# A change to a kernel

A Trainium2 kernel in Tile. Each change is traced through the code before it is run; then its result is given, and at the end why.

## The inputs

From the reference program:

~~~python
kernel_name = 'mk_xattn_ffn_d2_seqx_r2_418c9f'
~~~

The reference program's inputs, by name, type and shape:

~~~text
x: float32 [8, 100, 512]
ctx_1024: float32 [8, 722, 512]
L0_xattn_q_w: float32 [512, 512]
L0_xattn_q_b: float32 [512]
L0_xattn_k_w: float32 [512, 512]
L0_xattn_k_b: float32 [512]
L0_xattn_v_w: float32 [512, 512]
L0_xattn_v_b: float32 [512]
L0_xattn_o_w: float32 [512, 512]
L0_xattn_o_b: float32 [512]
L0_ffn_gamma: float32 [512]
L0_ffn_beta: float32 [512]
L0_ffn_Wg: float32 [8, 512]
L0_ffn_bg: float32 [8]
L0_ffn_W1: float32 [8, 2048, 512]
L0_ffn_b1: float32 [8, 2048]
L0_ffn_W2: float32 [8, 512, 2048]
L0_ffn_b2: float32 [8, 512]
L1_xattn_ln_g: float32 [512]
L1_xattn_ln_b: float32 [512]
L1_xattn_Wq: float32 [512, 1024]
L1_xattn_Wkv: float32 [512, 2048]
L1_xattn_Wm: float32 [512, 1024]
L1_xattn_Wo: float32 [1024, 512]
L1_xattn_bo: float32 [512]
L1_ffn_w_router: float32 [8, 512]
L1_ffn_w_gate: float32 [8, 1024, 512]
L1_ffn_w_up: float32 [8, 1024, 512]
L1_ffn_w_down: float32 [8, 512, 1024]
L1_ffn_ln_gamma: float32 [512]
L1_ffn_ln_beta: float32 [512]
~~~

## The kernel

This version passes the check below. Parts that the changes do not touch are left out, as marked.

~~~python
from contextlib import ExitStack
import concourse.bass as bass
import concourse.tile as tile
from concourse import mybir
from concourse.masks import make_causal_mask, make_identity
from concourse._compat import with_exitstack
F32 = mybir.dt.float32
AF = mybir.ActivationFunctionType
ALU = mybir.AluOpType
AX = mybir.AxisListType
P = 128
D = 512
DC = D // P
B, T, S = 8, 100, 722
NT = B * T
HALF = NT // 2
NTILE = -(-NT // P)
NE = 8
F0, F1 = 2048, 1024
H0, H1 = 32, 64
INNER = 1024
IC = INNER // P
NSC = -(-S // P)
SLAST = S - (NSC - 1) * P
NK = T + S
NKH = NK // 2
EPS = 1e-5
CAP = 2 * P
LAST = NT - NT // P * P
class Weights:
    def __init__(self, nc, pool, pieces):
        self.nc, self.pool, self.pieces, self.tiles = nc, pool, pieces, []
    def load(self, n):
        while len(self.tiles) < min(n, len(self.pieces)):
            t = self.pool.tile([P, 4, 512], F32, tag="w", name=f"w{len(self.tiles)}")
            self.nc.sync.dma_start(out=t, in_=self.pieces[len(self.tiles)])
            self.tiles.append(t)
    def get(self, k, ahead=7):
        self.load(k + 1 + ahead)
        return self.tiles[k]
@with_exitstack
def two_layers(ctx: ExitStack, tc: tile.TileContext, a: dict, out: bass.AP):
    nc = tc.nc
    x_in = a["x"].rearrange("b t d -> (b t) d")
    y_out = out.rearrange("b t d -> (b t) d")
    rows = [min(P, NT - i * P) for i in range(NTILE)]
    const = ctx.enter_context(tc.tile_pool(name="const", bufs=1))
    wpool = ctx.enter_context(tc.tile_pool(name="weights", bufs=8))
    small = ctx.enter_context(tc.tile_pool(name="small", bufs=2))
    pieces = [a[n] for n in ("q_w", "k_w", "v_w", "o_w")]
    W_L0F = len(pieces)
    for e in range(NE):
        pieces += [a["W1"][e, g] for g in range(4)] + [a["W2"][e, g] for g in range(4)]
    W_L1A = len(pieces)
    pieces += [a["Wq"][g] for g in range(2)] + [a["Wkv"][g] for g in range(4)]
    pieces += [a["Wm"][g] for g in range(2)] + [a["Wo"][g] for g in range(2)]
    W_L1F = len(pieces)
    for e in range(NE):
        pieces += [a[n][e, g] for g in range(2) for n in ("w_gate", "w_up")]
        pieces += [a["w_down"][e, g] for g in range(2)]
    weights = Weights(nc, wpool, pieces)
    x = const.tile([P, NTILE, D], F32, name="x")
    nc.vector.memset(x[:, NTILE - 1, :], 0.0)
    for i in range(NTILE):
        nc.scalar.dma_start(out=x[: rows[i], i, :], in_=x_in[i * P : i * P + rows[i]])
    ident = const.tile([P, P], F32, name="ident")
    make_identity(nc, ident)
    ones = const.tile([1, P], F32, name="ones")
    nc.vector.memset(ones, 1.0)
    eps = const.tile([P, 1], F32, name="eps")
    nc.vector.memset(eps, EPS)
    eps2 = const.tile([P, 1], F32, name="eps2")
    nc.vector.memset(eps2, EPS * EPS)
    rank = const.tile([P, NE], F32, name="rank")
    for e in range(NE):
        nc.vector.memset(rank[:, e : e + 1], float(NE - e))
    def param(name, shape, pool=const):
        t = pool.tile(shape, F32, name=f"p_{name}")
        nc.scalar.dma_start(out=t, in_=a[name])
        return t
    gamma0, beta0 = param("gamma", [P, DC]), param("beta", [P, DC])
    wg0, bg0 = param("Wg", [P, DC, NE]), param("bg", [1, NE])
    b1 = param("b1", [P, NE, F0 // P])
    gamma1, beta1 = param("ln_g", [P, DC]), param("ln_b", [P, DC])
    wg1 = param("w_router", [P, DC, NE])
    def moments(src, name):
        st = small.tile([P, 6], F32, tag="st", name=f"st_{name}")
        nc.vector.bn_stats(st, src)
        mv = small.tile([P, 2], F32, tag="mv", name=f"mv_{name}")
        nc.vector.bn_aggr(mv, st)
        return mv
    def factors(mv, tag, twice=False):
        r = small.tile([P, 1], F32, tag=f"r{tag}", name=f"r{tag}")
        if twice:
            nc.scalar.activation(r, mv[:, 1:], AF.Sqrt, bias=eps2, scale=1.0 + EPS)
        else:
            nc.scalar.activation(r, mv[:, 1:], AF.Sqrt, bias=eps)
        nc.vector.reciprocal(r, r)
        t = small.tile([P, 1], F32, tag=f"t{tag}", name=f"t{tag}")
        nc.vector.scalar_tensor_tensor(t, mv[:, :1], -1.0, r, ALU.mult, ALU.mult)
        return r, t
    def scaled(dst, src, r, t):
        nc.vector.tensor_scalar(dst, src, r, t, ALU.mult, ALU.add)
    def broadcast(name, shape, pool):
        t = pool.tile(shape, F32, name=f"p_{name}")
        nc.scalar.dma_start(out=t, in_=a[name].partition_broadcast(P))
        return t
    def to_columns(dst, src, t0, w, psum, gamma=None, beta=None):
        ps = psum.tile([P, DC, P], F32, tag="tp", name="ps_tp")
        for dc in range(DC):
            nc.tensor.transpose(ps[:, dc, :w], src[:w, dc * P : (dc + 1) * P], ident[:w, :w])
        if gamma is None:
            nc.scalar.copy(dst[:, :, t0 : t0 + w], ps[:, :, :w])
            return
        for dc in range(DC):
            nc.scalar.activation(
                dst[:, dc, t0 : t0 + w], ps[:, dc, :w], AF.Identity,
                bias=beta[:, dc : dc + 1], scale=gamma[:, dc : dc + 1],
            )
    def router_logits(lg, i, xT, wg, bg, psum, tag):
        w, t0 = rows[i], i * P
        ps = psum.tile([P, NE], F32, tag=tag, name="ps_lg")
        for dc in range(DC):
            nc.tensor.matmul(
                ps[:w], xT[:, dc, t0 : t0 + w], wg[:, dc, :], start=dc == 0, stop=dc == DC - 1 and bg is None
            )
        if bg is not None:
            nc.tensor.matmul(ps[:w], ones[:, :w], bg, start=False, stop=True)
        nc.vector.tensor_copy(lg[:w, i, :], ps[:w])
    def over_experts(t):
        return t.unsqueeze(2).to_broadcast([P, NTILE, NE])
    def largest(v, pool, name):
        m = pool.tile([P, NTILE], F32, tag=f"m_{name}", name=f"m_{name}")
        nc.vector.tensor_reduce(m, v, AX.X, ALU.max)
        at = pool.tile([P, NTILE, NE], F32, tag=f"at_{name}", name=f"at_{name}")
        nc.vector.tensor_tensor(at, v, over_experts(m), ALU.is_equal)
        nc.vector.tensor_tensor(at, at, rank.unsqueeze(1).to_broadcast([P, NTILE, NE]), ALU.mult)
        first = pool.tile([P, NTILE], F32, tag="first", name=f"first_{name}")
        nc.vector.tensor_reduce(first, at, AX.X, ALU.max)
        nc.vector.tensor_tensor(at, at, over_experts(first), ALU.is_equal)
        return m, at
    def two_largest(v, below, pool, name):
        m1, at1 = largest(v, pool, f"{name}1")
        rest = pool.tile([P, NTILE, NE], F32, tag="rest", name=f"rest_{name}")
        nc.vector.scalar_tensor_tensor(rest, at1, below, v, ALU.mult, ALU.add)
        m2, at2 = largest(rest, pool, f"{name}2")
        return m1, at1, m2, at2
    upper = const.tile([P, P], F32, name="upper")
    nc.gpsimd.memset(upper, 1.0)
    nc.gpsimd.affine_select(upper, upper, [[1, P]], ALU.is_gt, 0.0, base=0, channel_multiplier=-1)
    every = const.tile([P, P], F32, name="every")
    nc.vector.memset(every, 1.0)
    base = const.tile([P, NE], F32, name="base")
    leap = const.tile([P, NE], F32, name="leap")
    for e in range(NE):
        nc.vector.memset(base[:, e : e + 1], float(e * CAP))
        nc.vector.memset(leap[:, e : e + 1], float((NE - e - 1) * CAP + e * (NT - CAP)))
    def row_of(e, r):
        return e * CAP + r if r < CAP else NE * CAP + e * (NT - CAP) + r - CAP
    dram = ctx.enter_context(tc.tile_pool(name="dram", bufs=1, space=bass.MemoryType.DRAM))
    sent = dram.tile([NE * NT, D], F32, name="sent")
    answers = dram.tile([NE * NT, D], F32, name="answers")
    def places(at1, at2, pool, psum, tag, name):
        sel = pool.tile([P, NTILE + 1, NE], F32, tag="sel", name=f"sel_{name}")
        nc.vector.memset(sel[:, NTILE - 1 :, :], 0.0)
        nc.vector.tensor_tensor(sel[:, : NTILE - 1, :], at1[:, : NTILE - 1, :], at2[:, : NTILE - 1, :], ALU.add)
        nc.vector.tensor_tensor(
            sel[:LAST, NTILE - 1, :], at1[:LAST, NTILE - 1, :], at2[:LAST, NTILE - 1, :], ALU.add
        )
        before = pool.tile([P, NTILE + 1, NE], F32, tag="before", name=f"before_{name}")
        nc.vector.memset(before[:, 0, :], 0.0)
        for i in range(NTILE):
            nc.vector.tensor_tensor(before[:, i + 1, :], before[:, i, :], sel[:, i, :], ALU.add)
        ps = psum.tile([P, NTILE + 1, NE], F32, tag=tag, name=f"ps_rank_{name}")
        nc.tensor.matmul(ps, every, before, start=True, stop=False)
        nc.tensor.matmul(ps, upper, sel, start=False, stop=True)
        most = pool.tile([P, 1], F32, tag="most", name=f"most_{name}")
        nc.vector.tensor_reduce(most, ps[:, NTILE, :], AX.X, ALU.max)
        more = pool.tile([P, 1], mybir.dt.int32, tag="more", name=f"more_{name}")
        nc.vector.tensor_scalar(more, most, float(CAP), None, ALU.is_gt)
        rank = pool.tile([P, NTILE, NE], F32, tag="rank", name=f"rank_{name}")
        over = pool.tile([P, NTILE, NE], F32, tag="over", name=f"over_{name}")
        nc.vector.scalar_tensor_tensor(
            over, ps[:, :NTILE, :], float(CAP), leap.unsqueeze(1).to_broadcast([P, NTILE, NE]), ALU.is_ge, ALU.mult
        )
        nc.vector.tensor_tensor(rank, ps[:, :NTILE, :], base.unsqueeze(1).to_broadcast([P, NTILE, NE]), ALU.add)
        nc.vector.tensor_tensor(rank, rank, over, ALU.add)
        out = []
        for k, at in enumerate((at1, at2)):
            pick = pool.tile([P, NTILE, NE], F32, tag="pick", name=f"pick{k}_{name}")
            nc.vector.tensor_tensor(pick, at, rank, ALU.mult)
            place = pool.tile([P, NTILE], F32, tag="place", name=f"place{k}_{name}")
            nc.vector.tensor_reduce(place, pick, AX.X, ALU.add)
            whole = pool.tile([P, NTILE], mybir.dt.int32, tag=f"whole{k}", name=f"whole{k}_{name}")
            nc.vector.tensor_copy(whole, place)
            out.append(whole)
        return out, more
    def send(xn, where, name):
        for i in range(NTILE):
            w = rows[i]
            for k in range(2):
                d = nc.gpsimd.indirect_dma_start(
                    out=sent, out_offset=bass.IndirectOffsetOnAxis(ap=where[k][:w, i : i + 1], axis=0),
                    in_=xn[:w, i, :], in_offset=None,
                )
                tc.declare_no_dep(d.ins, group=f"send_{name}", reason="places differ")
                tc.add_to_no_dep_group(f"send_{name}", d.ins)
    def fetch(dst, where, i, k):
        w = rows[i]
        nc.gpsimd.indirect_dma_start(
            out=dst[:w, :], out_offset=None,
            in_=answers, in_offset=bass.IndirectOffsetOnAxis(ap=where[k][:w, i : i + 1], axis=0),
        )
    def arrived(e, r0, n, pool, psum, gamma=None, beta=None):
        xg = pool.tile([P, CAP // P, D], F32, tag="xg", name="xg")
        xT = pool.tile([P, DC, CAP], F32, tag="xgT", name="xgT")
        for s in range(-(-n // P)):
            w = min(P, n - s * P)
            row = row_of(e, r0) + s * P
            nc.gpsimd.dma_start(out=xg[:w, s, :], in_=sent[row : row + w, :])
            to_columns(xT, xg[:, s, :], s * P, w, psum, gamma, beta)
        return xT
    def answer(e, r0, n, h, w2, nf, pool, psum, bias=None):
        tiles = [(s * P, min(P, n - s * P)) for s in range(-(-n // P))]
        pys = [psum.tile([P, D], F32, tag="y", name="ps_y") for _ in tiles]
        for g in range(nf // 4):
            w = w2(g)
            for py, (s0, n_) in zip(pys, tiles):
                for j in range(4):
                    f = 4 * g + j
                    nc.tensor.matmul(
                        py[:n_], h[:, f, s0 : s0 + n_], w[:, j, :], start=f == 0, stop=f == nf - 1
                    )
        for py, (s0, n_) in zip(pys, tiles):
            y = pool.tile([P, D], F32, tag="y", name="y")
            if bias is None:
                nc.vector.tensor_copy(y[:n_], py[:n_])
            else:
                nc.vector.tensor_tensor(y[:n_], py[:n_], bias[:n_], ALU.add)
            row = row_of(e, r0) + s0
            nc.gpsimd.dma_start(out=answers[row : row + n_, :], in_=y[:n_])
    def rest(more, work):
        v = nc.values_load(more[:1, :1], min_val=0, max_val=1)
        with tc.If(v > 0), tc.tile_pool(name="rest", bufs=2) as rp:
            def piece(w):
                t = rp.tile([P, 4, 512], F32, tag="r", name="wr")
                nc.sync.dma_start(out=t, in_=w)
                return t
            for e in range(NE):
                for r0 in range(CAP, NT, CAP):
                    work(e, r0, min(CAP, NT - r0), piece)
    def columns_part(dst, xT, w, h, c, psum, evict):
        ps = psum.tile([P, 512], F32, tag="tp", name="ps_col")
        cols = slice(h * HALF, (h + 1) * HALF)
        for dc in range(DC):
            nc.tensor.matmul(
                ps[:, :HALF], w[c // 4][:, dc, (c % 4) * P : (c % 4 + 1) * P], xT[:, dc, cols],
                start=dc == 0, stop=dc == DC - 1,
            )
        evict(dst[:, c, cols], ps[:, :HALF])
    f0 = ctx.enter_context(ExitStack())
    fp = f0.enter_context(tc.tile_pool(name="f0", bufs=1))
    with tc.tile_pool(name="a0", bufs=1) as ap, tc.tile_pool(name="a0w", bufs=3) as aw, tc.tile_pool(
        name="a0s", bufs=1, space=bass.MemoryType.PSUM
    ) as ps_s, tc.tile_pool(name="a0p", bufs=2, space=bass.MemoryType.PSUM) as ps:
        w_q = weights.get(0, 0)
        cT = ap.tile([P, DC, B, T], F32, name="cT")
        for dc, queue in enumerate((nc.gpsimd, nc.gpsimd, nc.sync, nc.sync)):
            queue.dma_start(out=cT[:, dc], in_=a["ctxT"][dc * P : (dc + 1) * P, :, :T])
        cTf = cT.rearrange("p c b t -> p c (b t)")
        w_k, w_v, w_o = (weights.get(k, 0) for k in range(1, 4))
        weights.load(8)
        q_b, k_b = param("q_b", [P, DC], ap), param("k_b", [P, DC], ap)
        v_b, o_b = broadcast("v_b", [P, D], ap), broadcast("o_b", [P, D], ap)
        nc.vector.tensor_scalar(q_b, q_b, H0**-0.5, None, ALU.mult)
        mask = ap.tile([T, T], F32, name="mask")
        make_causal_mask(nc, mask, -1e30)
        nil = ap.tile([P, 1024], F32, name="nil")
        nc.gpsimd.memset(nil, 0.0)
        for t in (sent, answers):
            for r0, r1 in ((0, NE * CAP), (NE * CAP, NE * NT)):
                flat = t[r0:r1].rearrange("(p r) d -> p (r d)", p=P)
                for k in range(0, (r1 - r0) // P * D, 1024):
                    n = min(1024, (r1 - r0) // P * D - k)
                    if t is sent or r0:
                        nc.sync.dma_start(out=flat[:, k : k + n], in_=nil[:, :n])
        xT = ap.tile([P, DC, NT], F32, name="xT0")
        for i in range(NTILE):
            xn = aw.tile([P, D], F32, tag="xn", name="xn0")
            scaled(xn, x[:, i, :], *factors(moments(x[:, i, :], "a0"), "a"))
            to_columns(xT, xn, i * P, rows[i], ps)
            nc.gpsimd.tensor_tensor(x[:, i, :], x[:, i, :], o_b, ALU.add)
        qT = ap.tile([P, DC, NT], F32, name="qT0")
        kT = ap.tile([P, DC, NT], F32, name="kT0")
        v = ap.tile([T, B, D], F32, name="v0")
        def columns(c, part):
            dst, src, w, bias, scale = ((qT, xT, w_q, q_b, H0**-0.5), (kT, cTf, w_k, k_b, 1.0))[part // 2]
            columns_part(
                dst, src, [w], part % 2, c, ps,
                lambda o, i: nc.scalar.activation(o, i, AF.Identity, bias=bias[:, c : c + 1], scale=scale),
            )
        def values0(b):
            pv = ps.tile([T, D], F32, tag="tp", name="ps_v0")
            for dc in range(DC):
                nc.tensor.matmul(pv, cT[:, dc, b, :], w_v[:, dc, :], start=dc == 0, stop=dc == DC - 1)
            nc.vector.tensor_tensor(v[:, b, :], pv, v_b[:T], ALU.add)
        def weighed0(c, b):
            sc = ps_s.tile([T, 4, 512], F32, tag="sc", name="ps_sc0")
# ... lines 309 to 312 left out
            pr = aw.tile([T, 4, T], F32, tag="pr", name="pr0")
            nc.vector.tensor_tensor(pr, sc[:, :, :T], mask.unsqueeze(1).to_broadcast([T, 4, T]), ALU.add)
            m = small.tile([T, 4], F32, tag="m0", name="m0")
            nc.vector.tensor_reduce(m, pr, AX.X, ALU.max, negate=True)
            s = small.tile([T, 4], F32, tag="s0", name="s0")
# ... lines 318 to 322 left out
            wide = aw.tile([T, 4, H0], F32, tag="wide", name="wide0")
            nc.gpsimd.tensor_copy(wide, s.unsqueeze(2).to_broadcast([T, 4, H0]))
            return pr, wide
        def turned0(pr):
            pt = ps.tile([T, 4, T], F32, tag="tp", name="ps_pt0")
            for j in range(4):
                nc.tensor.transpose(pt[:, j, :], pr[:, j, :], ident[:T, :T])
            prT = aw.tile([T, 4, T], F32, tag="prT", name="prT0")
            nc.vector.tensor_copy(prT, pt)
            return prT
        def attended0(c, b, prT, wide):
            po = ps.tile([P, 2, T], F32, tag="av", name="ps_av0")
            nc.tensor.transpose(po[:, 1, :], wide.rearrange("t j d -> t (j d)"), ident[:T, :T])
            for j in range(4):
                r = slice(j * H0, (j + 1) * H0)
                nc.tensor.matmul(
                    po[r, 0, :], v[:, b, c * P + j * H0 : c * P + (j + 1) * H0], prT[:, j, :], start=True, stop=True
                )
            over = small.tile([P, T], F32, tag="over", name="over0")
            nc.scalar.copy(over, po[:, 1, :])
            nc.vector.tensor_tensor(qT[:, c, b * T : (b + 1) * T], po[:, 0, :], over, ALU.mult)
# ... lines 344 to 346 left out
        prs, prTs = {}, {}
        for n in range(len(units) + 2):
            if n < len(units):
                c, b = units[n]
                if c == 0:
# ... lines 352 to 355 left out
            if 0 <= n - 2:
                attended0(*units[n - 2], prTs.pop(n - 2), prs.pop(n - 2)[1])
            if 0 <= n - 1 < len(units):
                prTs[n - 1] = turned0(prs[n - 1][0])
        xl = fp.tile([P, NTILE, D], F32, name="xl0")
        xT = fp.tile([P, DC, NT], F32, name="xTf0")
        pr = fp.tile([P, NTILE, NE], F32, name="lg0")
        nc.vector.memset(pr, 0.0)
        for i in range(NTILE):
            w, t0 = rows[i], i * P
            po = ps.tile([P, D], F32, tag="tp", name="ps_o0")
            for c in range(DC):
                nc.tensor.matmul(po[:w], qT[:, c, t0 : t0 + w], w_o[:, c, :], start=c == 0, stop=c == DC - 1)
            nc.vector.tensor_tensor(x[:w, i, :], po[:w], x[:w, i, :], ALU.add)
            mv = moments(x[:, i, :], "f0")
            scaled(xl[:, i, :], x[:, i, :], *factors(mv, "b", twice=True))
            r, t = factors(mv, "a")
            nc.vector.tensor_scalar(r, r, 1.0, None, ALU.add)
            nc.scalar.activation(x[:, i, :], x[:, i, :], AF.Identity, bias=t, scale=r)
            to_columns(xT, xl[:, i, :], t0, w, ps, gamma0, beta0)
            router_logits(pr, i, xT, wg0, bg0, ps, "av")
        m = small.tile([P, NTILE], F32, tag="mr", name="m_f0")
        nc.vector.tensor_reduce(m, pr, AX.X, ALU.max)
        nc.vector.tensor_tensor(pr, pr, over_experts(m), ALU.subtract)
        nc.scalar.activation(pr, pr, AF.Exp)
        s = small.tile([P, NTILE], F32, tag="sr", name="s_f0")
        nc.vector.tensor_reduce(s, pr, AX.X, ALU.add)
        nc.vector.reciprocal(s, s)
        nc.vector.tensor_tensor(pr, pr, over_experts(s), ALU.mult)
        m1, at1, m2, at2 = two_largest(pr, -4.0, fp, "f0")
        where, more = places(at1, at2, fp, ps, "av", "f0")
        send(xl, where, "f0")
        s = small.tile([P, NTILE], F32, tag="sr", name="s2_f0")
        nc.vector.scalar_tensor_tensor(s, m1, 1.0, m2, ALU.mult, ALU.add)
        nc.vector.tensor_scalar(s, s, 1e-8, None, ALU.add)
        nc.vector.reciprocal(s, s)
        nc.vector.tensor_tensor(m1, m1, s, ALU.mult)
        nc.vector.tensor_tensor(m2, m2, s, ALU.mult)
    with f0, tc.tile_pool(name="f0w", bufs=2) as fw, tc.tile_pool(
        name="f0p", bufs=2, space=bass.MemoryType.PSUM
    ) as ps:
        weights.load(W_L0F + 8)
        NF = F0 // P
        def expert0(e, r0, n, w1, w2):
            b2 = fw.tile([P, D], F32, tag="b2", name="b2")
            nc.gpsimd.dma_start(out=b2, in_=a["b2"][e].partition_broadcast(P))
            xg = arrived(e, r0, n, fw, ps, gamma0, beta0)
            h = fw.tile([P, NF, CAP], F32, tag="h", name="h0")
            for g in range(NF // 4):
                w = w1(g)
                for j in range(4):
                    f = 4 * g + j
                    ph = ps.tile([P, CAP], F32, tag="h", name="ps_h0")
                    for dc in range(DC):
                        nc.tensor.matmul(
                            ph[:, :n], w[:, dc, j * P : (j + 1) * P], xg[:, dc, :n],
                            start=dc == 0, stop=dc == DC - 1,
                        )
                    nc.scalar.activation(h[:, f, :n], ph[:, :n], AF.Gelu, bias=b1[:, e, f : f + 1])
            answer(e, r0, n, h, w2, NF, fw, ps, b2)
        for e in range(NE):
            k = W_L0F + 8 * e
            expert0(e, 0, CAP, lambda g: weights.get(k + g), lambda g: weights.get(k + 4 + g))
        rest(more, lambda e, r0, n, piece: expert0(
            e, r0, n, lambda g: piece(a["W1"][e, g]), lambda g: piece(a["W2"][e, g])
        ))
        for i in range(NTILE):
            w = rows[i]
            for k, m in enumerate((m1, m2)):
                y = fw.tile([P, D], F32, tag=f"back{k}", name="back0")
                fetch(y, where, i, k)
                nc.vector.scalar_tensor_tensor(
                    x[:w, i, :], y[:w], m[:w, i : i + 1], x[:w, i, :], ALU.mult, ALU.add
                )
    with tc.tile_pool(name="a1", bufs=1) as ap, ExitStack() as later, tc.tile_pool(
        name="a1s", bufs=1, space=bass.MemoryType.PSUM
    ) as ps_s, tc.tile_pool(name="a1p", bufs=4, space=bass.MemoryType.PSUM) as ps:
        weights.load(W_L1A + 8)
        xT = ap.tile([P, DC, NT], F32, name="xT1")
        with tc.tile_pool(name="a1l", bufs=2) as lp:
            bo = lp.tile([P, D], F32, name="bo", bufs=1)
            nc.scalar.dma_start(out=bo, in_=a["bo"][0].partition_broadcast(P))
            for i in range(NTILE):
                xn = lp.tile([P, D], F32, tag="xn", name="xn1")
# ... lines 440 to 442 left out
        aw = later.enter_context(tc.tile_pool(name="a1w", bufs=2))
# ... lines 444 to 446 left out
        qT = ap.tile([P, IC, NT], F32, name="qT1")
# ... lines 448 to 450 left out
        def keys(cb, ic):
            mT = aw.tile([P, S], F32, tag="mT", name="mT")
            for h in range(2):
                pm = ps.tile([P, 512], F32, tag="tp", name="ps_m")
# ... lines 455 to 463 left out
        def values(mT):
            mv = aw.tile([P, NSC, P], F32, tag="mv", name="mv1")
            for c0, c1 in ((0, 4), (4, NSC)):
                pt = ps.tile([P, 4, P], F32, tag="tp", name="ps_mv")
# ... lines 468 to 476 left out
        def weighed(b, ic, kT, mT):
            q0, k0 = b * T, (b % 4) * T
            cut = NKH - T
            sums = small.tile([T, 2], F32, tag="sums", name="sums1")
            rows_ = [slice(j * H1, (j + 1) * H1) for j in range(2)]
            scs = [ps_s.tile([T, 2, 512], F32, tag=f"sc{j}", name="ps_sc1") for j in range(2)]
# ... lines 483 to 487 left out
            for j, sc in enumerate(scs):
                m = small.tile([T, 1], F32, tag=f"m1{j}", name="m1")
                nc.vector.tensor_reduce(m, sc[:, :, :NKH], AX.XY, ALU.max, negate=True)
                pr = aw.tile([T, NK], F32, tag=f"pr{j}", name="pr1")
# ... lines 492 to 498 left out
        def turned(prs, sums):
            out = []
            for j, pr in enumerate(prs):
                prT = aw.tile([P, NSC + 1, T], F32, tag=f"prT{j}", name="prT1")
                pt = ps.tile([P, NSC - 1, T], F32, tag="tp", name="ps_ptA")
# ... lines 504 to 506 left out
                pt = ps.tile([P, 2, T], F32, tag="tp", name="ps_ptB")
# ... lines 508 to 512 left out
            wide = small.tile([T, 2, H1], F32, tag="wide", name="wide1")
            nc.gpsimd.tensor_copy(wide, sums.unsqueeze(2).to_broadcast([T, 2, H1]))
            return out, wide
        def attended(b, ic, v, mv, prT, wide):
            po = ps.tile([P, 2, T], F32, tag="tp", name="ps_av1")
            nc.tensor.transpose(po[:, 1, :], wide.rearrange("t j d -> t (j d)"), ident[:T, :T])
            for c in range(NSC + 1):
                w = min(P, S - c * P) if c < NSC else T
                for j in range(2):
                    r = slice(j * H1, (j + 1) * H1)
                    vj = mv[:w, c, r] if c < NSC else v[:, ic * P + j * H1 : ic * P + (j + 1) * H1]
                    nc.tensor.matmul(po[r, 0, :], vj, prT[j][:w, c, :], start=c == 0, stop=c == NSC)
            over = small.tile([P, T], F32, tag="over", name="over1")
            nc.scalar.copy(over, po[:, 1, :])
            nc.vector.tensor_tensor(qT[:, ic, b * T : (b + 1) * T], po[:, 0, :], over, ALU.mult)
        def batch(b, kT):
            cb = aw.tile([P, DC, S], F32, tag="cb", name="cb")
            nc.scalar.dma_start(out=cb, in_=a["ctxT"][:, b, :].rearrange("(c p) s -> p c s", p=P))
            if b % 4 == 0:
                kT = ap.tile([P, IC, HALF], F32, tag="kT", name="kT1")
# ... lines 533 to 536 left out
            v = aw.tile([T, INNER], F32, tag="v", name="v1")
            for g in range(2):
                pv = ps.tile([T, 512], F32, tag="tp", name="ps_v1")
# ... lines 540 to 545 left out
        before = kT = None
# ... lines 547 to 559 left out
        for i in range(NTILE):
            w, t0 = rows[i], i * P
            po = ps.tile([P, D], F32, tag="tp", name="ps_o1")
            for c in range(IC):
                nc.tensor.matmul(
                    po[:w], qT[:, c, t0 : t0 + w], w_o[c // 4][:, c % 4, :], start=c == 0, stop=c == IC - 1
                )
            nc.vector.tensor_tensor(x[:w, i, :], po[:w], x[:w, i, :], ALU.add)
    with tc.tile_pool(name="f1", bufs=1) as fp, tc.tile_pool(name="f1w", bufs=2) as fw, tc.tile_pool(
        name="f1p", bufs=2, space=bass.MemoryType.PSUM
    ) as ps:
        weights.load(W_L1F + 7)
        gain = fp.tile([P, D], F32, name="gain")
        nc.scalar.dma_start(out=gain, in_=a["ln_gamma"].partition_broadcast(P))
        bias = fp.tile([P, D], F32, name="bias")
        nc.scalar.dma_start(out=bias, in_=a["ln_beta"].partition_broadcast(P))
        xT = fp.tile([P, DC, NT], F32, name="xTf1")
        xn = fp.tile([P, NTILE, D], F32, name="xnf1")
        lg = fp.tile([P, NTILE, NE], F32, name="lg1")
        nc.vector.memset(lg, 0.0)
        for i in range(NTILE):
            scaled(xn[:, i, :], x[:, i, :], *factors(moments(x[:, i, :], "f1"), "a"))
            to_columns(xT, xn[:, i, :], i * P, rows[i], ps)
            router_logits(lg, i, xT, wg1, None, ps, "rt")
        m1, at1, m2, at2 = two_largest(lg, -3e38, fp, "f1")
        where, more = places(at1, at2, fp, ps, "rt", "f1")
        send(xn, where, "f1")
        nc.vector.tensor_tensor(m2, m2, m1, ALU.subtract)
        nc.scalar.activation(m2, m2, AF.Exp)
        nc.vector.tensor_scalar(m1, m2, 1.0, None, ALU.add)
        nc.vector.reciprocal(m1, m1)
        nc.vector.tensor_tensor(m2, m2, m1, ALU.mult)
        NF = F1 // P
        def expert1(e, r0, n, wgu, wd):
            xg = arrived(e, r0, n, fw, ps)
            h = fw.tile([P, NF, CAP], F32, tag="h", name="h1")
            for g in range(NF // 4):
                wg, wu = wgu(g)
                for j in range(4):
                    pg = ps.tile([P, CAP], F32, tag="h", name="ps_g")
                    pu = ps.tile([P, CAP], F32, tag="rt", name="ps_u")
                    for p_, w_ in ((pg, wg), (pu, wu)):
                        for dc in range(DC):
                            nc.tensor.matmul(
                                p_[:, :n], w_[:, dc, j * P : (j + 1) * P], xg[:, dc, :n],
                                start=dc == 0, stop=dc == DC - 1,
                            )
                    sg = fw.tile([P, CAP], F32, tag="sg", name="sg")
                    nc.scalar.activation(sg[:, :n], pg[:, :n], AF.Silu)
                    nc.vector.tensor_tensor(h[:, 4 * g + j, :n], pu[:, :n], sg[:, :n], ALU.mult)
            answer(e, r0, n, h, wd, NF, fw, ps)
        for e in range(NE):
            k = W_L1F + 6 * e
            expert1(
                e, 0, CAP, lambda g: (weights.get(k + 2 * g), weights.get(k + 2 * g + 1, 6)),
                lambda g: weights.get(k + 4 + g),
            )
        rest(more, lambda e, r0, n, piece: expert1(
            e, r0, n, lambda g: (piece(a["w_gate"][e, g]), piece(a["w_up"][e, g])), lambda g: piece(a["w_down"][e, g])
        ))
        acc = fp.tile([P, NTILE, D], F32, name="acc")
        nc.vector.memset(acc[:, NTILE - 1, :], 0.0)
        for i in range(NTILE):
            w = rows[i]
            for k, m in enumerate((m1, m2)):
                y = fw.tile([P, D], F32, tag=f"back{k}", name="back1")
                fetch(y, where, i, k)
                if k == 0:
                    nc.vector.tensor_scalar(acc[:w, i, :], y[:w], m[:w, i : i + 1], None, ALU.mult)
                else:
                    nc.vector.scalar_tensor_tensor(
                        acc[:w, i, :], y[:w], m[:w, i : i + 1], acc[:w, i, :], ALU.mult, ALU.add
                    )
        for i in range(NTILE):
# ... lines 634 to 639 left out
def kernel(**inputs):
# ... lines 641 to 643 left out
    i = {k: np.asarray(v) for k, v in inputs.items()}
    def pieces(w):
        *n, r, c = w.shape
        w = w.reshape(*n, r // 512, 4, P, c // 512, 512)
        k = len(n)
        w = w.transpose(*range(k), k, k + 3, k + 2, k + 1, k + 4)
        return w.reshape(*n, -1, P, 4, 512)
    def down(v):
        return np.moveaxis(v.reshape(*v.shape[:-1], -1, P), -1, 0)
    def turned(w):
        return np.swapaxes(w, -1, -2)
    a0, f0, a1, f1 = "L0_xattn_", "L0_ffn_", "L1_xattn_", "L1_ffn_"
# ... lines 656 to 690 left out
    aps = {
        k[3:]: nc.dram_tensor(k, v.shape, mybir.dt.from_np(v.dtype), kind="ExternalInput").ap()
        for k, v in arrays.items()
    }
    out = nc.dram_tensor("out", (B, T, D), F32, kind="ExternalOutput").ap()
# ... lines 696 to 700 left out
~~~

## The check

Each version is built for the chip and then run in the instruction-level simulator with its race detector on. The run must end, and the outputs must be finite and agree with the reference within bounds. A version can fail by a data race, a semaphore race, a deadlock, NaN or inf, wrong values, a read of memory that it has not written, or a refusal by the build. The simulator fills memory that was never written with NaN and refuses most reads of bytes that still belong to an earlier tile. Tile gives a tile its slot at its first write; tiles of one tag take their slots in the order in which the code first writes them, while other ready work may be reordered; a deadlock over slots is found when the kernel is built.

## Change 1, to the kernel above

~~~diff
--- before.py
+++ after.py
@@ -25,7 +25,11 @@
 NK = T + S
 NKH = NK // 2
 EPS = 1e-5
-CAP = 2 * P
+CAPS = (256, 240, 228, 220, 204, 200, 184, 176)
+STARTS = tuple(sum(CAPS[:s]) for s in range(NE))
+CAP = CAPS[0]
+OVER = NT - CAPS[-1]
+ROWS = sum(CAPS) + NE * OVER
 LAST = NT - NT // P * P
 class Weights:
     def __init__(self, nc, pool, pieces):
@@ -33,7 +37,8 @@
     def load(self, n):
         while len(self.tiles) < min(n, len(self.pieces)):
             t = self.pool.tile([P, 4, 512], F32, tag="w", name=f"w{len(self.tiles)}")
-            self.nc.sync.dma_start(out=t, in_=self.pieces[len(self.tiles)])
+            piece = self.pieces[len(self.tiles)]
+            self.nc.sync.dma_start(out=t, in_=piece() if callable(piece) else piece)
             self.tiles.append(t)
     def get(self, k, ahead=7):
         self.load(k + 1 + ahead)
@@ -49,15 +54,18 @@
     small = ctx.enter_context(tc.tile_pool(name="small", bufs=2))
     pieces = [a[n] for n in ("q_w", "k_w", "v_w", "o_w")]
     W_L0F = len(pieces)
-    for e in range(NE):
-        pieces += [a["W1"][e, g] for g in range(4)] + [a["W2"][e, g] for g in range(4)]
+    owner = [None, None]
+    def of(layer, name, s, g):
+        return lambda: a[name][bass.ds(owner[layer][s], 1), g].rearrange("o p j n -> (o p) j n")
+    for s in range(NE):
+        pieces += [of(0, n, s, g) for n in ("W1", "W2") for g in range(4)]
     W_L1A = len(pieces)
     pieces += [a["Wq"][g] for g in range(2)] + [a["Wkv"][g] for g in range(4)]
     pieces += [a["Wm"][g] for g in range(2)] + [a["Wo"][g] for g in range(2)]
     W_L1F = len(pieces)
-    for e in range(NE):
-        pieces += [a[n][e, g] for g in range(2) for n in ("w_gate", "w_up")]
-        pieces += [a["w_down"][e, g] for g in range(2)]
+    for s in range(NE):
+        pieces += [of(1, n, s, g) for g in range(2) for n in ("w_gate", "w_up")]
+        pieces += [of(1, "w_down", s, g) for g in range(2)]
     weights = Weights(nc, wpool, pieces)
     x = const.tile([P, NTILE, D], F32, name="x")
     nc.vector.memset(x[:, NTILE - 1, :], 0.0)
@@ -150,16 +158,17 @@
     nc.gpsimd.affine_select(upper, upper, [[1, P]], ALU.is_gt, 0.0, base=0, channel_multiplier=-1)
     every = const.tile([P, P], F32, name="every")
     nc.vector.memset(every, 1.0)
-    base = const.tile([P, NE], F32, name="base")
-    leap = const.tile([P, NE], F32, name="leap")
-    for e in range(NE):
-        nc.vector.memset(base[:, e : e + 1], float(e * CAP))
-        nc.vector.memset(leap[:, e : e + 1], float((NE - e - 1) * CAP + e * (NT - CAP)))
-    def row_of(e, r):
-        return e * CAP + r if r < CAP else NE * CAP + e * (NT - CAP) + r - CAP
+    places_of = const.tile([P, 3, NE], F32, name="places_of")
+    count = const.tile([P, NE], F32, name="count")
+    for s in range(NE):
+        nc.vector.memset(count[:, s : s + 1], float(s))
+        for k, n in enumerate((STARTS[s], CAPS[s], sum(CAPS) + s * OVER - STARTS[s] - CAPS[s])):
+            nc.vector.memset(places_of[:, k, s : s + 1], float(n))
+    def row_of(s, r):
+        return STARTS[s] + r if r < CAPS[s] else sum(CAPS) + s * OVER + r - CAPS[s]
     dram = ctx.enter_context(tc.tile_pool(name="dram", bufs=1, space=bass.MemoryType.DRAM))
-    sent = dram.tile([NE * NT, D], F32, name="sent")
-    answers = dram.tile([NE * NT, D], F32, name="answers")
+    sent = dram.tile([ROWS, D], F32, name="sent")
+    answers = dram.tile([ROWS, D], F32, name="answers")
     def places(at1, at2, pool, psum, tag, name):
         sel = pool.tile([P, NTILE + 1, NE], F32, tag="sel", name=f"sel_{name}")
         nc.vector.memset(sel[:, NTILE - 1 :, :], 0.0)
@@ -174,27 +183,72 @@
         ps = psum.tile([P, NTILE + 1, NE], F32, tag=tag, name=f"ps_rank_{name}")
         nc.tensor.matmul(ps, every, before, start=True, stop=False)
         nc.tensor.matmul(ps, upper, sel, start=False, stop=True)
-        most = pool.tile([P, 1], F32, tag="most", name=f"most_{name}")
-        nc.vector.tensor_reduce(most, ps[:, NTILE, :], AX.X, ALU.max)
-        more = pool.tile([P, 1], mybir.dt.int32, tag="more", name=f"more_{name}")
-        nc.vector.tensor_scalar(more, most, float(CAP), None, ALU.is_gt)
-        rank = pool.tile([P, NTILE, NE], F32, tag="rank", name=f"rank_{name}")
-        over = pool.tile([P, NTILE, NE], F32, tag="over", name=f"over_{name}")
-        nc.vector.scalar_tensor_tensor(
-            over, ps[:, :NTILE, :], float(CAP), leap.unsqueeze(1).to_broadcast([P, NTILE, NE]), ALU.is_ge, ALU.mult
+        tot = ps[:, NTILE, :]
+        square = [P, NE, NE]
+        key = pool.tile([P, NE], F32, tag="key", name=f"key_{name}")
+        nc.vector.scalar_tensor_tensor(key, tot, float(NE), rank, ALU.mult, ALU.add)
+        hot = pool.tile(square, F32, tag="hot", name=f"hot_{name}")
+        nc.vector.tensor_tensor(
+            hot, key.unsqueeze(1).to_broadcast(square), key.unsqueeze(2).to_broadcast(square), ALU.is_gt
         )
-        nc.vector.tensor_tensor(rank, ps[:, :NTILE, :], base.unsqueeze(1).to_broadcast([P, NTILE, NE]), ALU.add)
-        nc.vector.tensor_tensor(rank, rank, over, ALU.add)
+        slot = pool.tile([P, NE], F32, tag="slot", name=f"slot_{name}")
+        nc.vector.tensor_reduce(slot, hot, AX.X, ALU.add)
+        nc.vector.tensor_tensor(
+            hot, slot.unsqueeze(2).to_broadcast(square), count.unsqueeze(1).to_broadcast(square), ALU.is_equal
+        )
+        three = [P, 3, NE, NE]
+        wide = pool.tile(three, F32, tag="wide", name=f"wide_{name}")
+        nc.vector.tensor_tensor(
+            wide, hot.unsqueeze(1).to_broadcast(three), places_of.unsqueeze(2).to_broadcast(three), ALU.mult
+        )
+        mine = pool.tile([P, 3, NE], F32, tag="mine", name=f"mine_{name}")
+        nc.vector.tensor_reduce(mine, wide, AX.X, ALU.add)
+        all_ = [P, NTILE, NE]
+        over = pool.tile(all_, F32, tag="over", name=f"over_{name}")
+        nc.vector.tensor_tensor(over, ps[:, :NTILE, :], mine[:, 1:2, :].to_broadcast(all_), ALU.is_ge)
+        nc.vector.tensor_tensor(over, over, mine[:, 2:3, :].to_broadcast(all_), ALU.mult)
+        where = pool.tile(all_, F32, tag="where", name=f"where_{name}")
+        nc.vector.tensor_tensor(where, ps[:, :NTILE, :], mine[:, 0:1, :].to_broadcast(all_), ALU.add)
+        nc.vector.tensor_tensor(where, where, over, ALU.add)
         out = []
         for k, at in enumerate((at1, at2)):
             pick = pool.tile([P, NTILE, NE], F32, tag="pick", name=f"pick{k}_{name}")
-            nc.vector.tensor_tensor(pick, at, rank, ALU.mult)
+            nc.vector.tensor_tensor(pick, at, where, ALU.mult)
             place = pool.tile([P, NTILE], F32, tag="place", name=f"place{k}_{name}")
             nc.vector.tensor_reduce(place, pick, AX.X, ALU.add)
             whole = pool.tile([P, NTILE], mybir.dt.int32, tag=f"whole{k}", name=f"whole{k}_{name}")
             nc.vector.tensor_copy(whole, place)
             out.append(whole)
-        return out, more
+        who = pool.tile(square, F32, tag="who", name=f"who_{name}")
+        nc.vector.tensor_tensor(
+            who, hot.rearrange("p e s -> p s e"), count.unsqueeze(1).to_broadcast(square), ALU.mult
+        )
+        first = pool.tile([P, NE], F32, tag="firsts", name=f"firsts_{name}")
+        nc.vector.tensor_reduce(first, who, AX.X, ALU.add)
+        experts = pool.tile([P, NE], mybir.dt.int32, tag="experts", name=f"experts_{name}")
+        nc.vector.tensor_copy(experts, first)
+        much = pool.tile([P, NE], F32, tag="much", name=f"much_{name}")
+        nc.vector.tensor_tensor(much, tot, mine[:, 1, :], ALU.is_gt)
+        most = pool.tile([P, 1], F32, tag="most", name=f"most_{name}")
+        nc.vector.tensor_reduce(most, much, AX.X, ALU.max)
+        more = pool.tile([P, 1], mybir.dt.int32, tag="more", name=f"more_{name}")
+        nc.vector.tensor_copy(more, most)
+        return out, more, experts, hot
+    def owners(layer, experts):
+        owner[layer] = [
+            nc.values_load(experts[:1, s : s + 1], engines=[mybir.EngineType.SP], min_val=0, max_val=NE - 1)
+            for s in range(NE)
+        ]
+    def by_order(hot, src, n, pool, name):
+        shape = [P, NE, n, NE]
+        wide = pool.tile(shape, F32, tag=f"o_{name}", name=f"o_{name}")
+        nc.vector.tensor_tensor(
+            wide, hot.rearrange("p e s -> p s e").unsqueeze(2).to_broadcast(shape),
+            src.unsqueeze(1).to_broadcast(shape), ALU.mult,
+        )
+        dst = pool.tile([P, NE, n], F32, name=f"s_{name}")
+        nc.vector.tensor_reduce(dst, wide, AX.X, ALU.add)
+        return dst
     def send(xn, where, name):
         for i in range(NTILE):
             w = rows[i]
@@ -221,33 +275,41 @@
             to_columns(xT, xg[:, s, :], s * P, w, psum, gamma, beta)
         return xT
     def answer(e, r0, n, h, w2, nf, pool, psum, bias=None):
-        tiles = [(s * P, min(P, n - s * P)) for s in range(-(-n // P))]
-        pys = [psum.tile([P, D], F32, tag="y", name="ps_y") for _ in tiles]
-        for g in range(nf // 4):
-            w = w2(g)
-            for py, (s0, n_) in zip(pys, tiles):
-                for j in range(4):
-                    f = 4 * g + j
+        ws = [w2(g) for g in range(nf // 4)]
+        yT = pool.tile([P, DC, CAP], F32, tag="yT", name="yT")
+        for half in range(2):
+            py = psum.tile([P, 2, CAP], F32, tag="y", name="ps_y")
+            for k in range(2):
+                dc = 2 * half + k
+                for f in range(nf):
                     nc.tensor.matmul(
-                        py[:n_], h[:, f, s0 : s0 + n_], w[:, j, :], start=f == 0, stop=f == nf - 1
+                        py[:, k, :n], ws[f // 4][:, f % 4, dc * P : (dc + 1) * P], h[:, f, :n],
+                        start=f == 0, stop=f == nf - 1,
                     )
-        for py, (s0, n_) in zip(pys, tiles):
+            for k in range(2):
+                dc = 2 * half + k
+                if bias is None:
+                    nc.vector.tensor_copy(yT[:, dc, :n], py[:, k, :n])
+                else:
+                    nc.vector.tensor_scalar(yT[:, dc, :n], py[:, k, :n], bias[:, dc : dc + 1], None, ALU.add)
+        for s in range(-(-n // P)):
+            w = min(P, n - s * P)
+            pt = psum.tile([P, DC, P], F32, tag="tp", name="ps_yt")
+            for dc in range(DC):
+                nc.tensor.transpose(pt[:w, dc, :], yT[:, dc, s * P : s * P + w], ident)
             y = pool.tile([P, D], F32, tag="y", name="y")
-            if bias is None:
-                nc.vector.tensor_copy(y[:n_], py[:n_])
-            else:
-                nc.vector.tensor_tensor(y[:n_], py[:n_], bias[:n_], ALU.add)
-            row = row_of(e, r0) + s0
-            nc.gpsimd.dma_start(out=answers[row : row + n_, :], in_=y[:n_])
-    def rest(more, work):
+            nc.vector.tensor_copy(y[:w], pt[:w].rearrange("p c d -> p (c d)"))
+            row = row_of(e, r0) + s * P
+            nc.gpsimd.dma_start(out=answers[row : row + w, :], in_=y[:w])
+    def rest(more, work, bufs):
         v = nc.values_load(more[:1, :1], min_val=0, max_val=1)
-        with tc.If(v > 0), tc.tile_pool(name="rest", bufs=2) as rp:
+        with tc.If(v > 0), tc.tile_pool(name="rest", bufs=bufs) as rp:
             def piece(w):
                 t = rp.tile([P, 4, 512], F32, tag="r", name="wr")
                 nc.sync.dma_start(out=t, in_=w)
                 return t
             for e in range(NE):
-                for r0 in range(CAP, NT, CAP):
+                for r0 in range(CAPS[e], NT, CAP):
                     work(e, r0, min(CAP, NT - r0), piece)
     def columns_part(dst, xT, w, h, c, psum, evict):
         ps = psum.tile([P, 512], F32, tag="tp", name="ps_col")
@@ -269,7 +331,6 @@
             queue.dma_start(out=cT[:, dc], in_=a["ctxT"][dc * P : (dc + 1) * P, :, :T])
         cTf = cT.rearrange("p c b t -> p c (b t)")
         w_k, w_v, w_o = (weights.get(k, 0) for k in range(1, 4))
-        weights.load(8)
         q_b, k_b = param("q_b", [P, DC], ap), param("k_b", [P, DC], ap)
         v_b, o_b = broadcast("v_b", [P, D], ap), broadcast("o_b", [P, D], ap)
         nc.vector.tensor_scalar(q_b, q_b, H0**-0.5, None, ALU.mult)
@@ -278,13 +339,13 @@
         nil = ap.tile([P, 1024], F32, name="nil")
         nc.gpsimd.memset(nil, 0.0)
         for t in (sent, answers):
-            for r0, r1 in ((0, NE * CAP), (NE * CAP, NE * NT)):
-                flat = t[r0:r1].rearrange("(p r) d -> p (r d)", p=P)
-                for k in range(0, (r1 - r0) // P * D, 1024):
-                    n = min(1024, (r1 - r0) // P * D - k)
+            for r0, r1 in ((0, sum(CAPS)), (sum(CAPS), ROWS)):
+                flat = t[r0:r1].rearrange("r d -> (r d)").rearrange("(p f) -> p f", p=P)
+                n = (r1 - r0) * D // P
+                for k in range(0, n, 1024):
                     if t is sent or r0:
-                        nc.sync.dma_start(out=flat[:, k : k + n], in_=nil[:, :n])
-        xT = ap.tile([P, DC, NT], F32, name="xT0")
+                        nc.sync.dma_start(out=flat[:, k : min(n, k + 1024)], in_=nil[:, : min(1024, n - k)])
+        xT = ap.tile([P, DC, NT], F32, tag="xT", name="xT0")
         for i in range(NTILE):
             xn = aw.tile([P, D], F32, tag="xn", name="xn0")
             scaled(xn, x[:, i, :], *factors(moments(x[:, i, :], "a0"), "a"))
@@ -357,8 +418,14 @@
                 attended0(*units[n - 2], prTs.pop(n - 2), prs.pop(n - 2)[1])
             if 0 <= n - 1 < len(units):
                 prTs[n - 1] = turned0(prs[n - 1][0])
+        b2 = param("b2", [NE, D], ap)
+        b2T = fp.tile([P, DC, NE], F32, name="b2T")
+        pt = ps.tile([P, DC, NE], F32, tag="av", name="ps_b2T")
+        for dc in range(DC):
+            nc.tensor.transpose(pt[:, dc, :], b2[:, dc * P : (dc + 1) * P], ident[:NE, :NE])
+        nc.vector.tensor_copy(b2T, pt)
         xl = fp.tile([P, NTILE, D], F32, name="xl0")
-        xT = fp.tile([P, DC, NT], F32, name="xTf0")
+        xT = ap.tile([P, DC, NT], F32, tag="xT", name="xTf0")
         pr = fp.tile([P, NTILE, NE], F32, name="lg0")
         nc.vector.memset(pr, 0.0)
         for i in range(NTILE):
@@ -378,13 +445,17 @@
         nc.vector.tensor_reduce(m, pr, AX.X, ALU.max)
         nc.vector.tensor_tensor(pr, pr, over_experts(m), ALU.subtract)
         nc.scalar.activation(pr, pr, AF.Exp)
-        s = small.tile([P, NTILE], F32, tag="sr", name="s_f0")
-        nc.vector.tensor_reduce(s, pr, AX.X, ALU.add)
-        nc.vector.reciprocal(s, s)
-        nc.vector.tensor_tensor(pr, pr, over_experts(s), ALU.mult)
+        total = small.tile([P, NTILE], F32, tag="sr", name="s_f0")
         m1, at1, m2, at2 = two_largest(pr, -4.0, fp, "f0")
-        where, more = places(at1, at2, fp, ps, "av", "f0")
+        where, more, experts, hot = places(at1, at2, fp, ps, "av", "f0")
+        owners(0, experts)
         send(xl, where, "f0")
+        b1s = by_order(hot, b1.rearrange("p e f -> p f e"), F0 // P, fp, "b1")
+        b2s = by_order(hot, b2T, DC, fp, "b2")
+        nc.vector.tensor_reduce(total, pr, AX.X, ALU.add)
+        nc.vector.reciprocal(total, total)
+        nc.vector.tensor_tensor(m1, m1, total, ALU.mult)
+        nc.vector.tensor_tensor(m2, m2, total, ALU.mult)
         s = small.tile([P, NTILE], F32, tag="sr", name="s2_f0")
         nc.vector.scalar_tensor_tensor(s, m1, 1.0, m2, ALU.mult, ALU.add)
         nc.vector.tensor_scalar(s, s, 1e-8, None, ALU.add)
@@ -397,8 +468,6 @@
         weights.load(W_L0F + 8)
         NF = F0 // P
         def expert0(e, r0, n, w1, w2):
-            b2 = fw.tile([P, D], F32, tag="b2", name="b2")
-            nc.gpsimd.dma_start(out=b2, in_=a["b2"][e].partition_broadcast(P))
             xg = arrived(e, r0, n, fw, ps, gamma0, beta0)
             h = fw.tile([P, NF, CAP], F32, tag="h", name="h0")
             for g in range(NF // 4):
@@ -411,14 +480,14 @@
                             ph[:, :n], w[:, dc, j * P : (j + 1) * P], xg[:, dc, :n],
                             start=dc == 0, stop=dc == DC - 1,
                         )
-                    nc.scalar.activation(h[:, f, :n], ph[:, :n], AF.Gelu, bias=b1[:, e, f : f + 1])
-            answer(e, r0, n, h, w2, NF, fw, ps, b2)
+                    nc.scalar.activation(h[:, f, :n], ph[:, :n], AF.Gelu, bias=b1s[:, e, f : f + 1])
+            answer(e, r0, n, h, w2, NF, fw, ps, b2s[:, e, :])
         for e in range(NE):
             k = W_L0F + 8 * e
-            expert0(e, 0, CAP, lambda g: weights.get(k + g), lambda g: weights.get(k + 4 + g))
+            expert0(e, 0, CAPS[e], lambda g: weights.get(k + g), lambda g: weights.get(k + 4 + g))
         rest(more, lambda e, r0, n, piece: expert0(
-            e, r0, n, lambda g: piece(a["W1"][e, g]), lambda g: piece(a["W2"][e, g])
-        ))
+            e, r0, n, lambda g: piece(of(0, "W1", e, g)()), lambda g: piece(of(0, "W2", e, g)())
+        ), 4)
         for i in range(NTILE):
             w = rows[i]
             for k, m in enumerate((m1, m2)):
@@ -568,7 +637,6 @@
     with tc.tile_pool(name="f1", bufs=1) as fp, tc.tile_pool(name="f1w", bufs=2) as fw, tc.tile_pool(
         name="f1p", bufs=2, space=bass.MemoryType.PSUM
     ) as ps:
-        weights.load(W_L1F + 7)
         gain = fp.tile([P, D], F32, name="gain")
         nc.scalar.dma_start(out=gain, in_=a["ln_gamma"].partition_broadcast(P))
         bias = fp.tile([P, D], F32, name="bias")
@@ -582,7 +650,9 @@
             to_columns(xT, xn[:, i, :], i * P, rows[i], ps)
             router_logits(lg, i, xT, wg1, None, ps, "rt")
         m1, at1, m2, at2 = two_largest(lg, -3e38, fp, "f1")
-        where, more = places(at1, at2, fp, ps, "rt", "f1")
+        where, more, experts, _ = places(at1, at2, fp, ps, "rt", "f1")
+        owners(1, experts)
+        weights.load(W_L1F + 7)
         send(xn, where, "f1")
         nc.vector.tensor_tensor(m2, m2, m1, ALU.subtract)
         nc.scalar.activation(m2, m2, AF.Exp)
@@ -611,12 +681,13 @@
         for e in range(NE):
             k = W_L1F + 6 * e
             expert1(
-                e, 0, CAP, lambda g: (weights.get(k + 2 * g), weights.get(k + 2 * g + 1, 6)),
+                e, 0, CAPS[e], lambda g: (weights.get(k + 2 * g), weights.get(k + 2 * g + 1, 6)),
                 lambda g: weights.get(k + 4 + g),
             )
         rest(more, lambda e, r0, n, piece: expert1(
-            e, r0, n, lambda g: (piece(a["w_gate"][e, g]), piece(a["w_up"][e, g])), lambda g: piece(a["w_down"][e, g])
-        ))
+            e, r0, n, lambda g: (piece(of(1, "w_gate", e, g)()), piece(of(1, "w_up", e, g)())),
+            lambda g: piece(of(1, "w_down", e, g)()),
+        ), 2)
         acc = fp.tile([P, NTILE, D], F32, name="acc")
         nc.vector.memset(acc[:, NTILE - 1, :], 0.0)
         for i in range(NTILE):
~~~

### Trace

**Step 1. The hunks in order.**
- Constants: `CAPS`, `STARTS`, `CAP = 256`, `OVER = 624`, `ROWS`. The capacities sum to 1708, so `ROWS = 1708 + 4992 = 6700`.
- `Weights.load` accepts callables. `of` builds an AP from a register in `owner[layer][s]`.
- `places_of [P,3,NE]` and `count` replace `base` and `leap`. `row_of` goes by slot. `sent` and `answers` have 6700 rows.
- `places` sorts experts by load and returns `experts` and `hot`. `owners` and `by_order` are new.
- `answer` computes transposed output in PSUM tag "y", transposes back through tag "tp", and uses new SBUF tag "yT".
- `rest` takes `bufs` (4, then 2).
- In a0, `weights.load(8)` is removed, zero fill is reshaped, xT0 and xTf0 share tag "xT", and b2T is built.
- Softmax normalisation moves after the selection. The expert calls use `CAPS[e]` and reordered biases. In f1, `weights.load(W_L1F + 7)` moves after `owners(1, ...)`.

**Step 2. Are callables ever called before `owner` is set?** Layer 0: a0 calls `weights.get(k, 0)` for k = 0 to 3, which stops at piece 3. `weights.load(W_L0F + 8)` comes after `owners(0, experts)`. The last get of layer 0 is piece W_L0F+63, and `load(W_L0F + 71)` reaches only W_L1A+6, which are plain APs. Layer 1: `weights.load(W_L1A + 8)` stays below W_L1F = W_L1A+10. The gets inside a1 are in left-out lines and cannot be checked. The printed calls are safe.

**Step 3. Sort arithmetic.** `rank` inside `places` now means the outer constant (8 down to 1), because the local of that name is gone. `key = 8*tot + rank` has no ties. `hot[e,e'] = key[e'] > key[e]`, summed over the last axis, gives slot 0 to the fullest expert. `tot` comes from `every` times `before[NTILE]` plus `upper` times a zero column, so every partition holds the same count. The second write of `hot` follows the reduction into `slot`, and gives `hot[e,s]`. `mine[k,e]` then picks start, capacity and leap. `key`, `over`, `where` and `much` each have one PSUM input, which the Trainium skill's page "PSUM — Partial Sum Buffer" allows to VectorE. Every pattern has at most three free dimensions.

**Step 4. Rows.** For r at or above the capacity, place = START + r + 1708 + 624s − START − CAPS[s], which equals `row_of`. Slot 0: rows 0..255. Slot 3: start 724, 220 rows. Slot 7: start 1532, ends at 1707, the last row before 1708. Overflow of slot 7 runs r0 = 176, 432, 688 with n = 256, 256, 112, and ends at 1708 + 7·624 + 624 = 6700. In bounds.

**Step 5. Is any row read unwritten?** Fill of `sent`: 1708·512/128 = 6832 elements per partition, six chunks of 1024 and one of 688; the second part has 19968, nineteen chunks and one of 512. `answers[0:1708]` is not filled, but slots 0 to 7 write exactly `CAPS[e]` rows each, before the fetches, and together they cover it. Overflow rows are filled. Nothing stays unwritten.

**Step 6. `experts` and the biases.** `who[s,e] = hot[e,s]*e` sums to the expert of slot s, in 0..7, and the integer copy is exact. SP alone loads the registers and SP alone issues the weight DMAs. `a["W1"][ds, g]` has shape [1,P,4,512], and the rearrangement merges the 1. `by_order` yields `dst[s,n]`, summing `hot[e,s]*src[n,e]`. b1 viewed as "p f e" gives n = 16; b2T [P,4,8] gives n = 4. Could its `dst` tiles, with a name but no tag, share one slot while both are live? `param` makes many live tiles through one variable `t` in a bufs=1 pool with distinct names; gamma0 and beta0 could not coexist otherwise. So `s_b1` and `s_b2` get separate slots.

**Step 7. `answer`.** Stationary `ws[f // 4][:, f % 4, dc*P:...]` is [128,128], moving `h[:, f, :n]` is [128,n], and the output is [128,n], features on partitions. `py` [P,2,256] is 2048 bytes, one bank. Group k=0 ends before k=1's start, so that start clearing the bank's bits costs nothing: the skill's PSUM page says only bits are cleared, not data. Both copies come after both groups in the code, and Tile tracks same-bank pairs. The back transpose takes [128,w] with `ident` to [w,128]; w = 128 and 112 for slot 1, 128 and 48 for slot 7. `bias[:, dc:dc+1]` is a legal per-partition scalar. Only `:n` of yT is read, and it was written.

**Step 8. Weight slots: does `ws = [w2(g) ...]` deadlock?** Eight slots. For expert 0 of layer 0, get(k+4) loads through k+11, whose slot was k+3's, already read. get(k+5) loads k+12, which needs the slot of k+4, whose readers come later in the code. get(k+7) goes through k+14, needing k+5 and k+6. The readers need only k+4..k+7, which are loaded, and h. None needs k+12. The blocked DMAs are on SP, while `sent` and `answers` traffic of this phase is on gpsimd. So the matmuls can be issued, k+4 is released, and k+12 follows. Layer 1: get(k+5) loads k+12 needing k+4, and likewise only k+4 and k+5 are read. No cycle.

**Step 9. `rest` slots.** Layer 0 holds four W2 pieces at once, and bufs=4 suffices; two would cycle. Layer 1 holds two pieces, with bufs=2.

**Step 10. PSUM banks.** a0: "sc" 4, "tp" 2, "av" 2, together 8; b2T uses "av". f0: tp, h, y, six banks. f1: tp, h, y, rt, eight.

**Step 11. SBUF in f0, where the total is near 212992 bytes.** Const: 17536. Weights: 65536. Small: about 2688 from printed tags. fp: xl0 14336, lg0 224, b2T 128, top-two 768, places 2880, o_b1 4096, s_b1 512, o_b2 1024, s_b2 128, together 24096. fw: xg 8192, xgT 8192, h 32768, yT 8192, y 4096, back 8192, together 69632. rest: 32768. The sum is 212256, 736 below 208 KiB. It fits, though unseen small tags of 368 bytes per buffer would break it. a0: ap 78304 and aw 17280 give 205440.

**Step 12. Shared "xT" and softmax.** xT0's last readers are the query columns, in the unit loop before xTf0's first write, so the slot frees. Unnormalised exponentials peak at 1, and −4 still removes the first. `total` is reduced from `pr`, which nothing modifies, and m1 and m2 are scaled before the 1e-8 step. The values match.

**Step 13. Weighing.** No printed line yields a fault. The riskiest new access is the prefetch of piece k+12 over k+4, closed by the readers' independence from k+12. What remains is the narrow SBUF sum, unseen gets in a1 and SP register use. The forecast is a pass.

Verdict before the run: it passes the check (chance of passing: 75 in 100).

### Result

The version passed the check.

## Why change 1 passed

A near version deadlocked:

~~~text
DeadlockException: Deadlock detected!
Tile xg_4545 (needed by I-4547, InstDMACopy from kernel.py::274) is waiting for a slot of tag 'xg' (without tag= or offset=, a tile's tag is its name) of pool 'f0w' (bufs=2); all of that tag's slots are held by xg_4119, xg_4341.
Tile wr_4028 (needed by I-4029, InstDMACopy from kernel.py::309) is waiting for a slot of tag 'r' of pool 'rest' (bufs=2); all of that tag's slots are held by wr_4024, wr_4026.
If the tiles on a line above must be live at the same time, raise bufs= for their tag or give some of them another tag.
  line 767, in kernel: with tile.TileContext(nc) as tc:
~~~

From that version to this one:

~~~diff
--- before.py
+++ after.py
@@ -302,7 +302,7 @@
             row = row_of(e, r0) + s * P
             nc.gpsimd.dma_start(out=answers[row : row + w, :], in_=y[:w])
-    def rest(more, work):
+    def rest(more, work, bufs):
         v = nc.values_load(more[:1, :1], min_val=0, max_val=1)
-        with tc.If(v > 0), tc.tile_pool(name="rest", bufs=2) as rp:
+        with tc.If(v > 0), tc.tile_pool(name="rest", bufs=bufs) as rp:
             def piece(w):
                 t = rp.tile([P, 4, 512], F32, tag="r", name="wr")
@@ -488,5 +488,5 @@
         rest(more, lambda e, r0, n, piece: expert0(
             e, r0, n, lambda g: piece(of(0, "W1", e, g)()), lambda g: piece(of(0, "W2", e, g)())
-        ))
+        ), 4)
         for i in range(NTILE):
             w = rows[i]
@@ -688,5 +688,5 @@
             e, r0, n, lambda g: (piece(of(1, "w_gate", e, g)()), piece(of(1, "w_up", e, g)())),
             lambda g: piece(of(1, "w_down", e, g)()),
-        ))
+        ), 2)
         acc = fp.tile([P, NTILE, D], F32, name="acc")
         nc.vector.memset(acc[:, NTILE - 1, :], 0.0)
~~~

The riskiest place is `ws = [w2(g) for g in range(nf // 4)]` in `answer`. The earlier code took `w = w2(g)` inside the loop and used each piece before taking the next. Now the code writes every piece before any matmul of `answer`, and each of the four output chunks `dc` reads every piece, so the first piece is last read after matmuls that need the last one.

In `rest`, layer 0 passes `piece(of(0, "W2", e, g)())` as `w2`, and `nf // 4` is 16 // 4 = 4, so four "r" tiles must be live at once. `with tc.If(v > 0), tc.tile_pool(name="rest", bufs=bufs) as rp:` together with `), 4)` gives four slots.

The near version had `bufs=2`. Its message says `wr_4028` waits for a slot of tag 'r', all held by `wr_4024` and `wr_4026`: the third W2 piece waits on the first two, whose last reads, at `dc` = 3, come after matmuls that need the third and fourth pieces. The line on `xg_4545` in pool 'f0w' is likely the same stall seen downstream, since 'f0w' is the same in both versions.

Layer 1 has 8 // 4 = 2 down pieces, so `), 2)` is enough. The main path draws on `wpool` with `bufs=8`. There four W2 pieces are held while prefetches queue behind them, and no reader of those four needs a later piece. The rule on slots comes from the message and the check's description.

On a chip. No chip run of this version is shown, and a pass in the simulator leaves that open.

The trace in hindsight. Step 9 decided it: four W2 pieces live at once in layer 0, two in layer 1, with `bufs` to match. Step 8 closed the same risk for the main pool. Step 2 left the gets inside a1 open as left-out lines. For Step 11, the build's acceptance settles that the space fits, and the run settles the SP registers as far as the simulator goes.

To carry over. When a change gathers all weight pieces in a list and reads each of them for every output chunk, count the pieces live at once in every pool that can supply them, the overflow path's included, against that pool's `bufs`.
